# A change to a kernel

A Trainium2 kernel in raw Bass. Each change is traced through the code before it is run; then its result is given, and at the end why.

## The inputs

From the reference program:

~~~python
kernel_name = 'mk_gps_d2_gnn_r8_85b6b7'
~~~

The reference program's inputs, by name, type and shape:

~~~text
x: float32 [1250, 768]
src: int32 [20000]
dst: int32 [20000]
L0_gnn_W: float32 [768, 768]
L0_gnn_b: float32 [768]
L0_mix_proj: float32 [256, 64]
L0_mix_ln1_g: float32 [768]
L0_mix_ln1_b: float32 [768]
L0_mix_ln2_g: float32 [768]
L0_mix_ln2_b: float32 [768]
L0_mix_W1: float32 [768, 384]
L0_mix_b1: float32 [384]
L0_mix_W2: float32 [384, 768]
L0_mix_b2: float32 [768]
L0_ffn_router_w: float32 [8, 768]
L0_ffn_w_fc: float32 [8, 768, 384]
L0_ffn_b_fc: float32 [8, 384]
L0_ffn_w_proj: float32 [8, 384, 768]
L0_ffn_b_proj: float32 [8, 768]
L1_gnn_W1: float32 [768, 256]
L1_gnn_a_src1: float32 [4, 64]
L1_gnn_a_dst1: float32 [4, 64]
L1_gnn_b1: float32 [256]
L1_gnn_W2: float32 [256, 256]
L1_gnn_a_src2: float32 [1, 256]
L1_gnn_a_dst2: float32 [1, 256]
L1_gnn_b2: float32 [256]
L1_gnn_Wm1: float32 [256, 256]
L1_gnn_bm1: float32 [256]
L1_gnn_Wm2: float32 [256, 768]
L1_gnn_bm2: float32 [768]
L1_mix_w_qkv: float32 [768, 2304]
L1_mix_w_proj: float32 [768, 768]
L1_mix_ln_in_g: float32 [768]
L1_mix_ln_in_b: float32 [768]
L1_mix_ln_out_g: float32 [768]
L1_mix_ln_out_b: float32 [768]
L1_ffn_Wg: float32 [768, 4]
L1_ffn_bg: float32 [4]
L1_ffn_W1: float32 [4, 768, 384]
L1_ffn_b1: float32 [4, 384]
L1_ffn_W2: float32 [4, 384, 768]
L1_ffn_b2: float32 [4, 768]
~~~

## The kernel

This version passes the check below. Parts that the changes do not touch are left out, as marked.

~~~python
from contextlib import ExitStack
import concourse.bass as bass
from concourse import mybir
F32 = mybir.dt.float32
BF16 = mybir.dt.bfloat16
F16 = mybir.dt.float16
I32 = mybir.dt.int32
U32 = mybir.dt.uint32
U16 = mybir.dt.uint16
ALU = mybir.AluOpType
ACT = mybir.ActivationFunctionType
AX = mybir.AxisListType
N, D = 1250, 768
PT = 125
NT = N // PT
KD = D // 128
HALF = D // 2
CHUNKS = ((0, 500), (500, 500), (1000, 250))
E = 20000
EC = E // PT
EPER = 5
EGROUP = EPER * PT
EGROUPS = 42
# ... lines 24 to 26 left out
HEADS0, DH0, M0 = 12, 64, 256
# ... lines 28 to 34 left out
SC0 = DH0 ** -0.25
NEG = -1e30
SLOTS = 4
class Chain:
    def __init__(self, eng, sem, base=0):
        self.eng, self.sem, self.base, self.n = eng, sem, base, 0
    def __call__(self, ins):
        self.n += 1
        ins.then_inc(self.sem, 1)
        self.eng.wait_ge(self.sem, self.base + self.n)
class Kit:
    def sem(self, name):
        self.sems.append(self.nc.alloc_semaphore(name=name))
        return self.sems[-1]
    def lasting_sem(self, name):
        return self.nc.alloc_semaphore(name=name)
# ... lines 51 to 60 left out
            def _(pool):
                for lo, hi in runs:
                    pool.sem_clear(range(lo, hi + 1))
# ... lines 64 to 67 left out
BOTH = 16 * len(PARTS)
def send(eng, out, in_, done):
    for p in PARTS:
        eng.dma_start(out[p], in_[p]).then_inc(done, 16)
def rows_of(dram):
    return dram.rearrange("(t p) d -> p t d", p=PT)
def chunks_of(dram):
    return dram.rearrange("(k p) n -> p k n", p=128)
def spread(dram, n):
    return dram.rearrange("(a n) -> a n", a=1).to_broadcast([PT, n])
def setup(nc, k, a):
    zeroed, made = k.sem("zeroed"), k.sem("made")
    with nc.Block() as block:
        @block.sync
        def _(sp):
            for i, loaded in enumerate(k.x_loaded):
                send(sp, k.X[:, 2 * i:2 * i + 2, :], rows_of(a["x"])[:, 2 * i:2 * i + 2, :], loaded)
# ... lines 85 to 104 left out
class Follow:
    def __init__(self, steps, load=None, act=None, dve=None, tail=None, finish=None, pool=None):
        self.steps, self.load, self.act, self.dve, self.tail, self.finish = steps, load, act, dve, tail, finish
        self.pool = pool
def later_bank(k, t, width=D):
    return k.PS[0:PT, 4 + 2 * (t % 2):6 + 2 * (t % 2), 0:width // 2]
def row_steps(k, W, w_loaded, ready, freed, width=D):
# ... lines 112 to 122 left out
def layernorm(nc, k, name, src, dst, gain=None, shift=None, spare=None, fold=False, follow=None, stats_made=None, pieces=None):
    stats, aggregated, deviation, inverse = (k.sem(f"{name}_{s}") for s in ("stats", "aggr", "std", "rstd"))
    normal, turned, stored, steps, loaded = (k.sem(f"{name}_{s}") for s in ("normal", "turned", "stored", "steps", "affine"))
    spared, squared, summed = (k.sem(f"{name}_{s}") for s in ("spared", "squared", "summed"))
    rows_affine = gain is not None and not fold
    with ExitStack() as ctx:
        st = stats_made if stats_made is not None else ctx.enter_context(nc.sbuf_tensor(f"{name}_st", [PT, NT, 2, 6], F32))
        mv = ctx.enter_context(nc.sbuf_tensor(f"{name}_mv", [PT, NT, 2], F32))
        std = ctx.enter_context(nc.sbuf_tensor(f"{name}_sd", [PT, NT], F32))
        rstd = ctx.enter_context(nc.sbuf_tensor(f"{name}_rs", [PT, NT], F32))
        gb = ctx.enter_context(nc.sbuf_tensor(f"{name}_gb", [PT, 2, D], F32)) if rows_affine else None
        gc = ctx.enter_context(nc.sbuf_tensor(f"{name}_gc", [128, 2, KD], F32)) if fold else None
# ... lines 135 to 235 left out
                def _(pool):
                    if spare is not None:
                        pool.memset(spare[0][:, :, :, DH0:DH0 + 1], 1.0).then_inc(spared, 1)
                    if follow is not None and follow.pool is not None:
                        follow.pool(pool)
# ... lines 241 to 256 left out
def turn_and_mlp(nc, k, name, src, dst, mlp, route, load_more):
    turned, stored = k.sem(f"{name}_turned"), k.sem(f"{name}_stored")
# ... lines 259 to 261 left out
        def _(sp):
            with nc.allow_non_contiguous_dma(reason="one bias value per partition"):
                mlp.load(sp)
                route.load(sp)
            load_more(sp)
            route.keep(sp)
            mlp.arrived(sp)
# ... lines 269 to 323 left out
def rows_product(pe, k, lhs, rhs, chunks, width, ready, freed, base=0):
    for t in range(NT):
        if t >= 2:
            pe.wait_ge(freed, base + t - 1)
# ... lines 328 to 335 left out
def halves(ap):
    return ap.rearrange("p (a n) -> p a n", a=2)
class EdgePlaces:
    def __init__(self, nc, k, a, ctx):
        sb = lambda n, sh, d=F32: ctx.enter_context(nc.sbuf_tensor(n, sh, d))
        self.k, self.a = k, a
        self.loaded, self.steps, self.filled, self.cleared = (
            k.sem(f"edges_{n}") for n in ("loaded", "steps", "filled", "cleared"))
        self.raw, self.ends = sb("edges_raw", [PT, 2, EC], I32), sb("edges_f", [PT, 2, EC])
# ... lines 345 to 351 stand in the diff
    def clear(self, sp):
        sp.wait_ge(self.loaded, 2 * BOTH)
        sp.wait_ge(self.filled, 1)
        send(sp, self.k.edge_list.rearrange("(p n) o -> p (n o)", p=PT), self.fill, self.cleared)
        sp.wait_ge(self.cleared, BOTH)
    def vector(self, dve):
        k, ends, firsts, past, tile = self.k, self.ends, self.firsts, self.past, self.tile
        dve.memset(self.fill[:], (PT + 1) * WORD).then_inc(self.filled, 1)
        link = Chain(dve, self.steps)
        dve.wait_ge(self.loaded, 2 * BOTH)
        link(dve.tensor_copy(ends[:], self.raw[:]))
        link(dve.tensor_scalar(firsts[:], k.iota[:, 1:NT], float(PT), None, ALU.mult))
        link(dve.tensor_tensor(past[:], ends[:, 0, :].rearrange("p (c o) -> p c o", o=1).to_broadcast([PT, EC, NT - 1]),
                               firsts[:].rearrange("p (o j) -> p o j", o=1).to_broadcast([PT, EC, NT - 1]), ALU.is_ge))
        link(dve.tensor_reduce(tile[:], past[:], AX.X, ALU.add))
        link(dve.scalar_tensor_tensor(out=ends[:, 0, :], in0=tile[:], scalar=-float(PT), in1=ends[:, 0, :],
                                      op0=ALU.mult, op1=ALU.add))
# ... lines 369 to 382 stand in the diff
        k.sem(f"count_{s}") for s in ("split", "iota", "zeroed", "hot", "counted", "kept", "added"))
    stats, aggregated, deviation, inverse, normal, turned, stored = (
        k.sem(f"ln2_{s}") for s in ("stats", "aggr", "std", "rstd", "normal", "turned", "stored"))
    weights, made, hidden, out, taken, biases, steps, rested = (
        k.sem(f"ffn0_{s}") for s in ("weights", "made", "hidden", "out", "taken", "biases", "steps", "rested"))
    k.features_back = k.lasting_sem("features_back")
    RING, UPS = 2 * EPER, 3 * KF
    with ExitStack() as ctx:
        sb = lambda n, sh, d=F32: ctx.enter_context(nc.sbuf_tensor(n, sh, d))
        A, B, G = sb("ffn0_w1", [128, KD, F0]), sb("ffn0_w2", [128, KF, D]), sb("ffn0_h", [128, KF, N])
        ba, bb, gb, gc = sb("ffn0_b1", [128, KF]), sb("ffn0_b2", [PT, D]), sb("gcn_b", [PT, D]), sb("ln2_gc", [128, 2, KD])
        st, mv = sb("ln2_st", [PT, NT, 2, 6]), sb("ln2_mv", [PT, NT, 2])
        std, rstd, H = sb("ln2_sd", [PT, NT]), sb("ln2_rs", [PT, NT]), sb("ln2_H", [PT, 3, D])
        parts, ends = sb("edge_parts", [PT, 2, EGROUPS * EPER], U32), sb("edge_ends", [PT, 2, EGROUPS * EPER])
        iota, part = sb("iota_nodes", [PT, N], F16), sb("count_part", [PT, 2, N], U16)
        hd, hs = sb("dst_hot", [PT, RING, N], BF16), sb("src_hot", [PT, RING, PT], BF16)
        bank = lambda p, n: k.PS[0:PT, 4 + p % 4, 0:n]
        with nc.Block() as block:
# ... lines 401 to 413 left out
            def _(pool):
                pool.iota(iota[:], pattern=[[1, N]], base=0, channel_multiplier=0,
                          allow_small_or_imprecise_dtypes=True).then_inc(iotas, 1)
                pool.memset(k.CT[:].rearrange("p t n -> p (t n)").bitcast(F32), 0.0).then_inc(zeroed, 1)
            @block.tensor
            def _(pe):
                def count(g):
# ... lines 421 to 476 left out
            def _(act):
# ... lines 478 to 499 left out
                act.activation(std[:].rearrange("p (t o) -> p t o", o=1), mv[:, :, 1:2], ACT.Sqrt,
                               bias=k.ln_eps[0:PT, :]).then_inc(deviation, 1)
# ... lines 502 to 515 left out
            def _(dve):
# ... lines 517 to 523 left out
                def add(g):
# ... lines 525 to 528 left out
                    rows = k.CT[:, bass.ds(tile, 1), :].rearrange("p o n -> p (o n)")
# ... lines 530 to 539 left out
                def take(t):
                    dve.wait_ge(out, t + 1)
                    dve.wait_ge(rested, t + 1)
                    dve.tensor_tensor(halves(k.X[:, t, :]), pair_bank(k, t), halves(k.X[:, t, :]), ALU.add).then_inc(taken, 1)
# ... lines 544 to 571 left out
                dve.tensor_tensor(bb[:], bb[:], gb[:], ALU.add).then_inc(steps, 1)
                dve.wait_ge(steps, 1)
# ... lines 574 to 585 left out
                    if t:
                        take(t - 1)
                add(EGROUPS - 2)
                add(EGROUPS - 1)
                take(NT - 1)
                dve.wait_ge(added, EGROUPS)
# ... lines 592 to 628 stand in the diff
        k.sem(f"gcn_{s}") for s in ("deg", "root", "dinv", "evens", "odds", "summed", "added"))
    HS = k.XN
    with ExitStack() as ctx:
        total = ctx.enter_context(nc.sbuf_tensor("gcn_total", [PT, N], U16))
        wide = ctx.enter_context(nc.sbuf_tensor("gcn_wide", [PT, N], F32))
        block_of = ctx.enter_context(nc.sbuf_tensor("gcn_block", [PT, 2, NT, PT], F32))
        root = ctx.enter_context(nc.sbuf_tensor("gcn_root", [PT, NT], F32))
        dinv = ctx.enter_context(nc.sbuf_tensor("gcn_dinv", [PT, NT], F32))
        with nc.Block() as block:
            @block.sync
            def _(sp):
                route.load(sp)
                sp.wait_ge(looped, NT)
                send(sp, k.counts, k.CT, saved)
                route.keep(sp, load_more)
                sp.wait_ge(saved, BOTH)
# ... lines 645 to 733 left out
    loaded, turned, copied = (k.sem(f"proj_{s}") for s in ("loaded", "turned", "copied"))
    with ExitStack() as ctx:
        sb = lambda n, sh: ctx.enter_context(nc.sbuf_tensor(n, sh, F32))
        H, squares, pdup = sb("H", [PT, NT, D]), sb("squares", [PT, 2, D]), sb("pdup", [128, 2, 2, DH0])
        def load(sp):
            pv = a["L0_mix_proj"].rearrange("(c p) d -> p c d", p=128)
            for j in range(2):
                sp.dma_start(pdup[:, :, j, :], pv).then_inc(loaded, 16)
            sp.wait_ge(loaded, 32)
        def steps(pe, t):
            if t == NT - 1:
                pe.wait_ge(loaded, 32)
                for c in range(2):
                    mm = pe.transpose(k.PS[:, 7, c * 128:(c + 1) * 128],
                                      pdup[:, c, :, :].rearrange("p a d -> p (a d)"), k.ident[:])
                mm.then_inc(turned, 1)
# ... lines 750 to 758 left out
def favor(nc, k, a, background=None):
# ... lines 760 to 764 left out
        sb = lambda n, sh: ctx.enter_context(nc.sbuf_tensor(n, sh, F32))
        HV, htp, eps, proj, DG = k.HV, sb("fav_htp", [128, 2, N]), sb("fav_eps", [128, 1]), k.proj, k.DG
# ... lines 767 to 782 left out
                def _(pool):
                    background(pool)
            @block.sync
            def _(sp):
                sp.wait_ge(k.edges_placed, 16 * EC)
                send(sp, k.WORDS, k.edge_list.rearrange("(g p c) o -> p g (c o)", p=PT, c=EPER), k.words_loaded)
# ... lines 789 to 989 left out
        sb = lambda n, sh: ctx.enter_context(nc.sbuf_tensor(f"{name}_{n}", sh, F32))
        self.k, self.weights, self.func, self.src, self.chunks = k, (w1, b1, w2, b2), func, src, chunks
        self.loaded, self.made, self.stored, self.out, self.added, self.rested = (
            k.sem(f"{name}_{s}") for s in ("loaded", "hidden", "stored", "out", "added", "rested"))
        self.outs = hidden // 128
        self.A, self.B = sb("w1", [128, chunks, hidden]), sb("w2", [128, self.outs, D])
        self.ba, self.bb, self.G = sb("b1", [128, self.outs]), sb("b2", [PT, D]), sb("h", [128, self.outs, N])
    def load(self, sp):
        w1, b1, w2, b2 = self.weights
        sp.dma_start(self.A[:], chunks_of(w1)).then_inc(self.loaded, 16)
        sp.dma_start(self.ba[:], b1.rearrange("(k p) -> p k", p=128)).then_inc(self.loaded, 16)
        sp.dma_start(self.B[:], chunks_of(w2)).then_inc(self.loaded, 16)
        send(sp, self.bb, spread(b2, D), self.loaded)
# ... lines 1003 to 1041 left out
class RowRouter:
    TURN, SCORE = 4, 6
    def __init__(self, nc, k, name, gate, gate_bias, experts, top, transposed, ctx):
        sb = lambda n, sh, d=F32: ctx.enter_context(nc.sbuf_tensor(f"{name}_{n}", sh, d))
        self.k, self.gate, self.gate_bias, self.experts, self.top = k, gate, gate_bias, experts, top
        self.transposed = transposed
        self.gr, self.G, self.bg = sb("gr", [experts, D]), sb("G", [128, KD, experts]), sb("bg", [PT, experts])
        self.Z, self.F, self.L8 = sb("Z", [PT, 2, D]), sb("F", [128, 2, KD, PT]), sb("L8", [8, PT])
        self.mv, self.std, self.rstd = sb("mv", [PT, NT, 2]), sb("std", [PT, NT]), sb("rstd", [PT, NT])
# ... lines 1051 to 1053 left out
            k.sem(f"{name}_{n}") for n in ("loaded", "gates", "counted", "aggr", "std", "rstd", "normal", "turned",
                                           "stored", "scored", "copied", "back", "padded", "logits", "best", "chosen"))
        self.kept = [k.sem(f"{name}_kept{i}") for i in range(2)]
        self.loads = 16 * (1 + (gate_bias is not None))
    def load(self, sp):
        if self.transposed:
            sp.dma_start(self.gr[:], self.gate).then_inc(self.loaded, 16)
        else:
            sp.dma_start(self.G[:], chunks_of(self.gate)).then_inc(self.loaded, 16)
        if self.gate_bias is not None:
            sp.dma_start(self.bg[:], spread(self.gate_bias, self.experts)).then_inc(self.loaded, 16)
    def keep(self, sp, also=None):
# ... lines 1066 to 1165 left out
    def finish(self, dve):
# ... lines 1167 to 1169 left out
        if self.top == 2:
            dve.tensor_tensor(k.weight[:, 1, :].rearrange("p (t o) -> p t o", o=1), M8[:, :, 1:2], M8[:, :, 0:1],
                              ALU.subtract).then_inc(self.chosen, 1)
def statistics(dve, k, t):
    for h in range(2):
        dve.bn_stats(k.ST[:, t, h, :], k.X[:, t, h * HALF:(h + 1) * HALF]).then_inc(k.counted, 1)
class Bins:
    def __init__(self, nc, k, name, ids, columns, bins, group, groups, POS, BG, bank, ctx):
        sb = lambda n, sh, d=F32: ctx.enter_context(nc.sbuf_tensor(f"{name}_{n}", sh, d))
        self.k, self.ids, self.columns, self.bins, self.group, self.groups = k, ids, columns, bins, group, groups
        self.POS, self.BG, self.bank = POS, BG, bank
        self.steps, self.counted, self.summed, self.read, self.positioned = (
            k.sem(f"{name}_{s}") for s in ("steps", "counted", "summed", "read", "positioned"))
        self.most = -(-columns * PT // group)
        self.hot, self.scan, self.zero = (sb(n, [PT, bins, columns]) for n in ("hot", "scan", "zero"))
        self.base, self.own, self.ng, self.cum, self.off = (sb(n, [PT, bins]) for n in ("base", "own", "ng", "cum", "off"))
        self.sums = sb("sums", [PT, 2, bins])
# ... lines 1187 to 1199 stand in the diff
        link(dve.tensor_tensor(hot[:], ids.rearrange("p (o c) -> p o c", o=1).to_broadcast([PT, bins, columns]),
                               over_cols(k.iota[:, 0:bins]), ALU.is_equal))
        link(dve.tensor_tensor_scan(flat(scan[:]), flat(hot[:]), flat(zero[:]), 0.0, ALU.add, ALU.add))
        link(dve.memset(base[:], 0.0))
        link(dve.tensor_copy(base[:, 1:bins].rearrange("p (b o) -> p b o", o=1),
                             scan[:, 0:bins - 1, columns - 1:columns]))
# ... lines 1206 to 1211 stand in the diff
        link(dve.tensor_scalar(more[:], k.iota[:, 0:most].rearrange("p (o j) -> p o j", o=1)
                               .to_broadcast([PT, bins, most]), float(group), None, ALU.mult))
        link(dve.tensor_tensor(more[:], tot.rearrange("p (b o) -> p b o", o=1)
                               .to_broadcast([PT, bins, most]), more[:], ALU.is_gt))
        link(dve.tensor_reduce(ng[:], more[:], AX.X, ALU.add))
        link(dve.tensor_tensor_scan(cum[:], ng[:], zero[:, 0, 0:bins], 0.0, ALU.add, ALU.add))
        link(dve.tensor_tensor(off[:], cum[:], ng[:], ALU.subtract))
        link(dve.tensor_scalar(off[:], off[:], float(group), -1.0, ALU.mult, ALU.add))
        link(dve.tensor_tensor(off[:], off[:], base[:], ALU.subtract))
        link(dve.tensor_tensor(off[:], off[:], before, ALU.add))
        link(dve.tensor_tensor(scan[:], scan[:], over_cols(off[:]), ALU.add))
        link(dve.tensor_tensor(scan[:], scan[:], hot[:], ALU.mult))
# ... lines 1224 to 1230 stand in the diff
        link(dve.tensor_tensor(late[:], k.iota[:, 0:groups].rearrange("p (g o) -> p g o", o=1)
                               .to_broadcast([PT, groups, bins]),
                               cum[:].rearrange("p (o b) -> p o b", o=1).to_broadcast([PT, groups, bins]),
                               ALU.is_ge))
        link(dve.tensor_reduce(bg[:], late[:], AX.X, ALU.add))
        link(dve.tensor_scalar(BG, bg[:], float(bins - 1), None, ALU.min))
    def tensor(self, pe):
        k, bins = self.k, self.bins
        pe.wait_ge(self.counted, 1)
        pe.matmul(k.PS[0:PT, self.bank, 0:bins], k.before[:], self.own[:], start=True, stop=True)
        pe.matmul(k.PS[0:PT, self.bank, 64:64 + bins], k.ones[0:PT, 0:PT], self.own[:], start=True, stop=True)\
            .then_inc(self.summed, 1)
        pe.wait_ge(self.read, 1)
class SlotList:
    READY = 3
    def __init__(self, k, name, place, columns, groups, top, LT, TG, bank, hot, room):
        self.k, self.place, self.columns, self.groups, self.top = k, place, columns, groups, top
        self.LT, self.TG, self.bank, self.hot = LT, TG, bank, hot
        self.steps, self.lanes, self.valued, self.listed, self.taken, self.ready = (
            k.sem(f"{name}_{s}") for s in ("steps", "lanes", "valued", "listed", "taken", "ready"))
        cut = lambda lo, n, w: room[:, lo:lo + n * w].rearrange("p (c g) -> p c g", g=w)
        past, own = columns * (groups + 1), columns * groups
        self.past, self.own = cut(0, columns, groups + 1), cut(past, columns, groups)
# ... lines 1254 to 1257 left out
    def vector(self, dve):
        k, columns, groups, top = self.k, self.columns, self.groups, self.top
        past, own, value, hot, pos = self.past, self.own, self.value, self.hot, self.place
        starts, rest = self.starts[:, 0:groups + 1], self.rest[:, 0:columns]
        link = Chain(dve, self.steps)
# ... lines 1263 to 1267 left out
        link(dve.scalar_tensor_tensor(out=rest, in0=rest, scalar=-float(PT), in1=pos, op0=ALU.mult, op1=ALU.add))
# ... lines 1269 to 1285 left out
    def take(self, dve):
        k, groups, spare, nodes = self.k, self.groups, self.spare[:, 0:self.groups], self.nodes[:, 0:self.groups]
        link = Chain(dve, self.taken)
# ... lines 1289 to 1291 left out
        link(dve.scalar_tensor_tensor(out=nodes, in0=listed[:, groups:2 * groups], scalar=float(PT), in1=nodes,
                                      op0=ALU.mult, op1=ALU.add))
# ... lines 1294 to 1305 left out
def experts_mlp(nc, k, name, b1, w2, b2, experts, top, W1, w1_loaded, W2, w2_loaded, out):
    columns = top * NT
    groups = top * NT + experts - 1
    assert groups % 2 == 1
    LT, TG, BU, BG = k.LT[:, 0:groups], k.TG[:, 0:groups], k.BU[:, 0:groups], k.BG[:, 0:groups]
# ... lines 1311 to 1318 left out
    with ExitStack() as ctx:
        sb = lambda n, sh: ctx.enter_context(nc.sbuf_tensor(f"{name}_{n}", sh, F32))
        ids = sb("ids", [PT, top, NT])
# ... lines 1322 to 1326 left out
        XT, GT = cut(first, 2 * D, KD, PT), cut(first, 2 * D + KD * PT, KF, PT)
        Y, BR, HB = cut(second, 0, 2, D), cut(second, 2 * D, 2, D), second[:, 4 * D:4 * D + F0]
        XR = sb("XR", [PT, 2, D]) if top == 1 else None
        place = Bins(nc, k, f"{name}_bin", ids[:].rearrange("p j t -> p (j t)"), columns, experts, PT, groups, None, BG,
                     7, ctx)
# ... lines 1332 to 1335 left out
            def _(sp):
                with nc.allow_non_contiguous_dma(reason="one bias value per partition"):
                    for e in range(experts):
                        sp.dma_start(ba[:, e, :], b1[e, :].rearrange("(k p) -> p k", p=128)).then_inc(s["b"], 16)
                load_experts(sp, w2, W2, w2_loaded, experts)
                sp.wait_ge(s["b"], 16 * experts)
                for i in range(2):
                    sp.wait_ge(placed[i], done(groups - 1 - (groups - 1 - i) % 2))
# ... lines 1344 to 1534 left out
            def _(sp):
                made = k.y_rows.rearrange("(j t p) d -> p t j d", j=2, p=PT)
                for t in range(NT):
                    send(sp, YG[:, t, :, :], made[:, t, :, :], got[t])
            @block.scalar
            def _(act):
                act.activation(w1, w1, ACT.Exp).then_inc(raised, 1)
# ... lines 1542 to 1572 left out
    loaded, made, stored, one, vectors, sums = (
        k.sem(f"ft2_{s}") for s in ("loaded", "made", "stored", "one", "vectors", "sums"))
    with ExitStack() as ctx:
        W = ctx.enter_context(nc.sbuf_tensor("ft2_W", [128, 2, HID], F32))
# ... lines 1577 to 1579 left out
            def _(sp):
                sp.dma_start(W[:], chunks_of(a["L1_gnn_W2"])).then_inc(loaded, 16)
                load_vectors(sp, av, a["L1_gnn_a_src2"], a["L1_gnn_a_dst2"], vectors)
                sp.wait_ge(loaded, 16)
                sp.wait_ge(vectors, 32)
            @block.gpsimd
            def _(pool):
                pool.memset(hx[:, :, :, HID:HID + 1], 1.0).then_inc(one, 1)
            @block.tensor
            def _(pe):
                pe.wait_ge(loaded, 16)
                for t in range(NT):
                    if t >= 2:
                        pe.wait_ge(stored, t - 1)
                    for c in range(2):
                        mm = pe.matmul(k.PS[0:PT, t % 2, 0:HID], GT[:, c, t * PT:(t + 1) * PT], W[:, c, :],
                                       start=(c == 0), stop=(c == 1))
                    mm.then_inc(made, 1)
            @block.scalar
            def _(act):
                for t in range(NT):
                    act.wait_ge(made, t + 1)
                    act.activation(hx[:, t, 0, 0:HID], k.PS[0:PT, t % 2, 0:HID], ACT.Copy).then_inc(stored, 1)
                    peaks.make(act, t)
            @block.vector
            def _(dve):
                dve.wait_ge(vectors, 32)
                for t in range(NT):
                    dve.wait_ge(stored, t + 1)
                    dot_heads(dve, k, sums, hx, t, av, tmp, AS, AD, 1, HID)
                    dve.wait_ge(sums, 4 * t + 4)
                    peaks.take(dve, t)
class Peaks:
    def __init__(self, k, name, heads, AS, RUN, absent, far):
        self.k, self.heads, self.AS, self.RUN, self.absent, self.far = k, heads, AS, RUN, absent, far
        self.made, self.run = k.sem(f"{name}_absent"), k.sem(f"{name}_run")
# ... lines 1616 to 1632 left out
        sb = lambda n, sh, d=F32: ctx.enter_context(nc.sbuf_tensor(f"{name}_{n}", sh, d))
        self.nc, self.k, self.name, self.heads, self.AS, self.AD = nc, k, name, heads, AS, AD
# ... lines 1635 to 1647 left out
                def _(pool):
                    pool.memset(k.sel[:], 0.0).then_inc(zeroed, 1)
                    pool.wait_ge(zeroed, 1)
                    pool.affine_select(out=k.sel[:], in_=k.sel[:], compare_op=ALU.not_equal, fill=1.0, base=0,
                                       pattern=[[-1, 8], [0, PT]], channel_multiplier=1).then_inc(chosen, 1)
                    pool.wait_ge(chosen, 1)
# ... lines 1654 to 1771 left out
                def take(h):
                    act.wait_ge(s["sum"], NT * (h + 1))
                    if h:
                        act.wait_ge(normal, h)
                    for b, (lo, n) in enumerate(CHUNKS):
                        ins = act.activation(sums[:, lo:lo + n], ACC[:, b, 0:n], ACT.Copy)
                    ins.then_inc(taken, 1)
# ... lines 1779 to 1832 left out
            def _(sp):
                sp.dma_start(bb[:], spread(bias, HID)).then_inc(loaded, 16)
                sp.wait_ge(loaded, 16)
# ... lines 1836 to 1848 left out
            def _(act):
                for q in range(parts):
                    for t in range(NT):
                        g.exps(act, P1, P2, q * NT + t, 0, t, q * span, span)
# ... lines 1853 to 2025 left out
            def _(pool):
                for t in range(NT):
                    pool.wait_ge(s["vf"], t + 1)
                    if t == 0:
                        pool.tensor_copy(kvS[:], kv[:, 0, :]).then_inc(s["kv"], 1)
                    else:
                        pool.wait_ge(s["kv"], t)
                        pool.tensor_tensor(kvS[:], kvS[:], kv[:, t % 2, :], ALU.add).then_inc(s["kv"], 1)
            @block.scalar
            def _(act):
                for t in range(NT):
                    act.wait_ge(s["q"], t + 1)
                    act.activation(sq[:], pair_bank(k, t), ACT.Square, accum_out=ss[:, t:t + 1]).then_inc(s["qs"], 1)
                    act.wait_ge(s["qs"], t + 1)
                    act.activation(rn[:, t:t + 1], ss[:, t:t + 1], ACT.Sqrt).then_inc(s["qr"], 1)
# ... lines 2041 to 2062 left out
def mixer_out(nc, k, a, st, peaks, far):
    loaded, made, added, back, fars = (k.sem(f"lin_{n}") for n in ("wp", "y", "added", "counts_back", "far"))
    with ExitStack() as ctx:
        W = ctx.enter_context(nc.sbuf_tensor("lin_Wp", [128, KD, D], F32))
        def load(sp):
            sp.dma_start(W[:], chunks_of(a["L1_mix_w_proj"])).then_inc(loaded, 16)
            send(sp, k.CT, k.counts, back)
# ... lines 2070 to 2083 left out
        layernorm(nc, k, "lno", k.XN, k.XN, a["L1_mix_ln_out_g"], a["L1_mix_ln_out_b"], fold=True, stats_made=st,
                  follow=Follow(row_steps(k, W, (loaded, 16), made, added), load=load, act=absent, dve=add,
                                tail=arrived))
def experts_layer(nc, k, name, experts, top, b1, w2, b2, W1, w1_loaded, out):
    with nc.sbuf_tensor(f"{name}_W2", [128, experts, KF, D], F32) as W2:
# ... lines 2089 to 2092 left out
def norm_room(nc, k, c, part):
    k.XN = c.enter_context(nc.sbuf_tensor(f"XN_{part}", [PT, NT, D], F32))
    k.FT = c.enter_context(nc.sbuf_tensor(f"FT_{part}", [128, KD, N], F32))
def program(nc, a, out):
    with ExitStack() as ctx:
# ... lines 2098 to 2112 left out
        with nc.Block() as block:
            @block.vector
            def _(dve):
                dve.memset(k.ln_eps[:], LN_EPS).then_inc(epsd, 1)
        k.x_loaded = [k.sem(f"x_loaded{i}") for i in range(NT // 2)]
        setup(nc, k, a)
        def first_weights(c, name, experts, side):
            return (c.enter_context(nc.sbuf_tensor(f"{name}_W1", [128, experts, KD, F0], F32, side=side)),
                    k.lasting_sem(f"{name}_w1_loaded"))
        rows, counts, last = ExitStack(), ExitStack(), ExitStack()
        with ExitStack() as ce:
            k.KEY, k.EPOS = (ce.enter_context(nc.sbuf_tensor(n, [PT, EC], U32)) for n in ("KEY", "EPOS"))
            k.ETILE = ce.enter_context(nc.sbuf_tensor("ETILE", [PT, EGROUPS], I32))
            k.WORDS = ce.enter_context(nc.sbuf_tensor("edge_words", [PT, EGROUPS, EPER], U32))
# ... lines 2127 to 2141 stand in the diff
        with ExitStack() as cw:
            W1, w1_loaded = first_weights(cw, "moe0", EXP0, "left")
            with rows, counts, ExitStack() as c2:
                route = RowRouter(nc, k, "moe0_rt", a["L0_ffn_router_w"], None, EXP0, 2, True, c2)
                def load_expert(sp, t):
                    if t < EXP0:
                        sp.dma_start(W1[:, t, :, :], chunks_of(a["L0_ffn_w_fc"][t, :, :])).then_inc(w1_loaded, 16)
                gcn(nc, k, a, load_expert, route)
            experts_layer(nc, k, "moe0", EXP0, 2, a["L0_ffn_b_fc"], a["L0_ffn_w_proj"], a["L0_ffn_b_proj"], W1, w1_loaded, None)
        with ExitStack() as c1:
            norm_room(nc, k, c1, "layer1")
            with ExitStack() as c2:
                hx = c2.enter_context(nc.sbuf_tensor("hx1", [PT, NT, HEADS1, HID // HEADS1 + 1], F32))
                AS, AD = (c2.enter_context(nc.sbuf_tensor(n, [PT, NT, HEADS1], F32)) for n in ("AS", "AD"))
                st = c2.enter_context(nc.sbuf_tensor("mixed_stats", [PT, NT, 2, 6], F32))
                linear_mixer(nc, k, a, st, hx, AS, AD)
                k.CT = c2.enter_context(nc.sbuf_tensor("CTb", [PT, NT, N], U16))
                RUN = c2.enter_context(nc.sbuf_tensor("RUN", [PT, HEADS1, N], F32))
                slots = c2.enter_context(nc.sbuf_tensor("absent", [PT, 2, N], BF16))
                k.sel = c2.enter_context(nc.sbuf_tensor("sel", [8, 8, PT], F32))
                far = c2.enter_context(nc.sbuf_tensor("far", [PT, 1], F32))
# ... lines 2163 to 2167 left out
                sums, tmp = spent[0:width + 1, 0:N], spent[0:width, N:2 * N]
# ... lines 2169 to 2187 left out
def kernel(**inputs):
# ... lines 2189 to 2198 left out
    Kit.rows_dram = nc.dram_tensor("normal_rows", (N, D), F32, kind="Internal").ap()
    Kit.x_rows = nc.dram_tensor("x_rows", (N, D), F32, kind="Internal").ap()
    Kit.y_rows = nc.dram_tensor("y_rows", (2 * N, D), F32, kind="Internal").ap()
    Kit.edge_list = nc.dram_tensor("edge_list", (EGROUPS * EGROUP, 1), U32, kind="Internal").ap()
    Kit.features = nc.dram_tensor("gcn_features", (N, D), F32, kind="Internal").ap()
    Kit.counts = nc.dram_tensor("counts", (PT, NT, N), U16, kind="Internal").ap()
# ... lines 2205 to 2207 left out
~~~

## The check

Each version is built for the chip and then run in the instruction-level simulator with its race detector on. The run must end, and the outputs must be finite and agree with the reference within bounds. A version can fail by a data race, a semaphore race, a deadlock, NaN or inf, wrong values, a read of memory that it has not written, or a refusal by the build. The simulator fills memory that was never written with NaN and refuses most reads of bytes that still belong to an earlier tile.

## Change 1, to the kernel above

~~~diff
--- before.py
+++ after.py
@@ -345,7 +345,7 @@
         self.firsts, self.past, self.tile = (sb("tile_firsts", [PT, NT - 1]), sb("edges_past", [PT, EC, NT - 1]),
                                              sb("edges_tile", [PT, EC]))
         self.fill = sb("edge_fill_words", [PT, EPER * EGROUPS], U32)
-        self.bins = Bins(nc, k, "edge_bin", self.tile[:], EC, NT, EGROUP, EGROUPS, k.EPOS[:], k.ETILE[:], 4, ctx)
+        self.bins = Bins(nc, k, "edge_bin", self.tile[:], EC, NT, EGROUP, EGROUPS, k.EPOS[:], k.ETILE[:], 6, ctx)
     def load(self, sp):
         send(sp, self.raw[:, 0, :], self.a["src"].rearrange("(p c) -> p c", c=EC), self.loaded)
         send(sp, self.raw[:, 1, :], self.a["dst"].rearrange("(p c) -> p c", c=EC), self.loaded)
@@ -369,14 +369,13 @@
         link(dve.scalar_tensor_tensor(out=ends[:, 1, :], in0=ends[:, 0, :], scalar=float(WORD),
                                       in1=ends[:, 1, :], op0=ALU.mult, op1=ALU.add))
         link(dve.tensor_copy(k.KEY[:], ends[:, 1, :]))
-        self.bins.vector(dve)
-        self.bins.owners(dve)
-SCATTERED = (30, 60, EC)
+        self.bins.count(dve)
+SCATTERED = (40, EC)
 def scatter_edges(pool, k, part):
     for c in range(SCATTERED[part - 1] if part else 0, SCATTERED[part]):
         pool.indirect_dma_start(out=k.edge_list, out_offset=bass.IndirectOffsetOnAxis(ap=k.EPOS[:, c:c + 1], axis=0),
                                 in_=k.KEY[:, c:c + 1], in_offset=None).then_inc(k.edges_placed, 16)
-    if part == 2:
+    if part == 1:
         pool.wait_ge(k.edges_placed, 16 * EC)
 def ffn_and_counts(nc, k, a):
     split, iotas, zeroed, hot, counted, kept, added = (
@@ -592,37 +591,168 @@
                 dve.wait_ge(taken, NT)
 DOWN_COUNTS = tuple(range(25 + 2 * t, 27 + 2 * t) for t in range(7)) + tuple(range(39 + t, 40 + t) for t in range(3))
 assert DOWN_COUNTS[-1][-1] == EGROUPS - 1
-def normal_and_features(nc, k, a):
-    loaded, made, stored, kept = (k.sem(f"gcn_{s}") for s in ("w", "made", "stored", "kept"))
+SQUARES = {5: (0, 1), 6: (2, 3), 7: (4, 5), 8: (6, 7), 9: (8, 9)}
+def opening(nc, k, a):
+    stats, aggregated, root0, root1, small, normal, turned, stored = (
+        k.sem(f"ln0_{s}") for s in ("stats", "aggr", "root0", "root1", "small", "normal", "turned", "stored"))
+    weights, made, taken = (k.sem(f"features_{s}") for s in ("weights", "made", "taken"))
+    kept = [k.sem(f"features_kept{i}") for i in range(2)]
+    folds, affine, gained, rows, plain, squared, summed, ones = (
+        k.sem(f"heads_{s}") for s in ("folds", "affine", "gained", "rows", "plain", "squared", "summed", "ones"))
+    loaded, proj_turned, copied = (k.sem(f"proj_{s}") for s in ("loaded", "turned", "copied"))
+    k.edges_placed = k.lasting_sem("edges_placed")
     with ExitStack() as ctx:
-        HS = ctx.enter_context(nc.sbuf_tensor("HS_made", [PT, NT, D], F32))
-        W = ctx.enter_context(nc.sbuf_tensor("gcn_W", [128, KD, D], F32))
+        sb = lambda n, sh: ctx.enter_context(nc.sbuf_tensor(f"open_{n}", sh, F32))
+        W, HS, F = sb("W", [128, KD, D]), sb("HS", [PT, 4, D]), sb("F", [128, 2, KD, PT])
+        st, mv, std0, std1, r0, r01 = sb("st", [PT, NT, 2, 6]), sb("mv", [PT, NT, 2]), *(
+            sb(n, [PT, NT]) for n in ("std0", "std1", "r0", "r01"))
+        gc, gb, squares, pdup = sb("gc", [128, 2, KD]), sb("gb", [PT, 2, D]), sb("squares", [PT, 2, D]), sb("pdup", [128, 2, 2, DH0])
         edges = EdgePlaces(nc, k, a, ctx)
-        product = row_steps(k, W, (loaded, 16), made, stored)
-        def load(sp):
-            sp.dma_start(W[:], chunks_of(a["L0_gnn_W"])).then_inc(loaded, 16)
-            edges.load(sp)
-        def steps(pe, t):
-            if t == 4:
-                pe.wait_ge(stored, t - 1)
-                edges.bins.tensor(pe)
-            product(pe, t)
-        def save(sp):
-            edges.clear(sp)
-            for i in range(0, NT, 2):
-                sp.wait_ge(stored, i + 2)
-                send(sp, rows_of(k.features)[:, i:i + 2, :], HS[:, i:i + 2, :], kept)
-            sp.wait_ge(kept, BOTH * NT // 2)
-        def take(act, t):
-            act.wait_ge(made, t + 1)
-            act.activation(halves(HS[:, t, :]), later_bank(k, t), ACT.Copy).then_inc(stored, 1)
-        def scatter(pool):
-            pool.wait_ge(edges.cleared, BOTH)
-            pool.wait_ge(edges.bins.positioned, 1)
-            scatter_edges(pool, k, 0)
-        k.edges_placed = k.lasting_sem("edges_placed")
-        layernorm(nc, k, "ln0", k.X, k.XN, pieces=k.x_loaded,
-                  follow=Follow(steps, load=load, act=take, tail=save, finish=edges.vector, pool=scatter))
+        col = lambda ap: ap.rearrange("p (t o) -> p t o", o=1)
+        by_head = lambda ap: ap.rearrange("p (h d) -> p h d", d=DH0)
+        pair = lambda t: k.PS[0:PT, 2 + 2 * (t % 2):4 + 2 * (t % 2), 0:HALF]
+        with nc.Block() as block:
+            @block.sync
+            def _(sp):
+                edges.load(sp)
+                sp.dma_start(W[:], chunks_of(a["L0_gnn_W"])).then_inc(weights, 16)
+                with nc.allow_non_contiguous_dma(reason="one gain or shift per partition"):
+                    for i, v in enumerate(("L0_mix_ln1_g", "L0_mix_ln1_b")):
+                        sp.dma_start(gc[:, i, :], a[v].rearrange("(k p) -> p k", p=128)).then_inc(folds, 16)
+                for i, v in enumerate(("L0_mix_ln1_g", "L0_mix_ln1_b")):
+                    send(sp, gb[:, i, :], spread(a[v], D), affine)
+                for j in range(2):
+                    sp.dma_start(pdup[:, :, j, :], a["L0_mix_proj"].rearrange("(c p) d -> p c d", p=128)).then_inc(loaded, 16)
+                edges.clear(sp)
+                for i in range(NT // 2):
+                    sp.wait_ge(taken, 2 * i + 2)
+                    send(sp, rows_of(k.features)[:, 2 * i:2 * i + 2, :], HS[:, 2 * (i % 2):2 * (i % 2) + 2, :], kept[i % 2])
+                sp.wait_ge(kept[0], BOTH * 3)
+                sp.wait_ge(kept[1], BOTH * 2)
+            @block.gpsimd
+            def _(pool):
+                pool.memset(k.HV[:, :, :, DH0:DH0 + 1], 1.0).then_inc(ones, 1)
+                pool.wait_ge(edges.cleared, BOTH)
+                pool.wait_ge(edges.bins.positioned, 1)
+                scatter_edges(pool, k, 0)
+            @block.tensor
+            def _(pe):
+                def features(t):
+                    if t == 0:
+                        pe.wait_ge(weights, 16)
+                    if t >= 2:
+                        pe.wait_ge(taken, t - 1)
+                    for h in range(2):
+                        for c in range(KD):
+                            mm = pe.matmul(pair(t)[:, h, :], F[:, t % 2, c, :], W[:, c, h * HALF:(h + 1) * HALF],
+                                           start=(c == 0), stop=(c == KD - 1))
+                    mm.then_inc(made, 1)
+                for t in range(NT):
+                    pe.wait_ge(normal, t + 1)
+                    if t >= 1:
+                        pe.wait_ge(stored, t)
+                    for c in range(KD):
+                        mm = pe.transpose(k.PS[:, c // 3, (c % 3) * PT:(c % 3 + 1) * PT],
+                                          k.XN[:, t, c * 128:(c + 1) * 128], k.ident[0:PT, 0:PT])
+                    mm.then_inc(turned, 1)
+                    if t >= 1:
+                        features(t - 1)
+                    if t == 2:
+                        edges.bins.tensor(pe)
+                    if t == 5:
+                        pe.wait_ge(loaded, 32)
+                        for c in range(2):
+                            mm = pe.transpose(k.PS[:, 7, c * 128:(c + 1) * 128],
+                                              pdup[:, c, :, :].rearrange("p a d -> p (a d)"), k.ident[:])
+                        mm.then_inc(proj_turned, 1)
+                features(NT - 1)
+            @block.scalar
+            def _(act):
+                def take(t):
+                    act.wait_ge(made, t + 1)
+                    if t >= 4 and t % 2 == 0:
+                        act.wait_ge(kept[t // 2 % 2], BOTH * (t // 4))
+                    act.activation(halves(HS[:, t % 4, :]), pair(t), ACT.Copy, scale=std1[:, t:t + 1]).then_inc(taken, 1)
+                act.wait_ge(aggregated, NT)
+                act.activation(col(std0[:]), mv[:, :, 1:2], ACT.Sqrt, bias=k.ln_eps[0:PT, :]).then_inc(root0, 1)
+                act.wait_ge(small, 3)
+                act.activation(std1[:], r01[:], ACT.Sqrt, bias=k.ln_eps[0:PT, :]).then_inc(root1, 1)
+                act.wait_ge(folds, 32)
+                act.wait_ge(root1, 1)
+                for t in range(NT):
+                    act.wait_ge(turned, t + 1)
+                    if t >= 2:
+                        act.wait_ge(made, t - 1)
+                    act.activation(F[:, t % 2].rearrange("p (a b) n -> p a b n", a=2),
+                                   k.PS[:, 0:2, 0:3 * PT].rearrange("p a (b n) -> p a b n", b=3), ACT.Copy)
+                    for c in range(KD):
+                        ins = act.activation(k.FT[:, c, t * PT:(t + 1) * PT],
+                                             k.PS[:, c // 3, (c % 3) * PT:(c % 3 + 1) * PT],
+                                             ACT.Identity, bias=gc[:, 1, c:c + 1], scale=gc[:, 0, c:c + 1])
+                    ins.then_inc(stored, 1)
+                    if t >= 1:
+                        take(t - 1)
+                    for i in SQUARES.get(t, ()):
+                        act.wait_ge(rows, i + 1)
+                        if i >= 2:
+                            act.wait_ge(summed, i - 1)
+                        act.activation(by_head(squares[:, i % 2, :]), k.HV[:, i, :, 0:DH0], ACT.Square).then_inc(squared, 1)
+                take(NT - 1)
+            @block.vector
+            def _(dve):
+                def heads(t):
+                    dve.tensor_tensor(k.HV[:, t, :, 0:DH0], by_head(k.XN[:, t, :]), by_head(gb[:, 0, :]), ALU.mult)\
+                        .then_inc(gained, 1)
+                    dve.wait_ge(gained, t + 1)
+                    dve.tensor_tensor(k.HV[:, t, :, 0:DH0], k.HV[:, t, :, 0:DH0], by_head(gb[:, 1, :]), ALU.add)\
+                        .then_inc(rows, 1)
+                    dve.wait_ge(turned, t + 1)
+                    dve.tensor_scalar(k.XN[:, t, :], k.X[:, t, :], mv[:, t, 0:1], r0[:, t:t + 1],
+                                      ALU.subtract, ALU.mult).then_inc(plain, 1)
+                def sums(t):
+                    dve.wait_ge(squared, t + 1)
+                    dve.tensor_reduce(k.DG[:, t, :], by_head(squares[:, t % 2, :]), AX.X, ALU.add).then_inc(summed, 1)
+                for t in range(NT):
+                    if t % 2 == 0:
+                        dve.wait_ge(k.x_loaded[t // 2], BOTH)
+                    for h in range(2):
+                        dve.bn_stats(st[:, t, h, :], k.X[:, t, h * HALF:(h + 1) * HALF]).then_inc(stats, 1)
+                dve.wait_ge(stats, 2 * NT)
+                for t in range(NT):
+                    dve.bn_aggr(mv[:, t, :], st[:, t, :, :]).then_inc(aggregated, 1)
+                link = Chain(dve, small)
+                dve.wait_ge(aggregated, NT)
+                dve.wait_ge(root0, 1)
+                link(dve.reciprocal(r0[:], std0[:]))
+                link(dve.tensor_tensor(col(r01[:]), mv[:, :, 1:2], col(r0[:]), ALU.mult))
+                link(dve.tensor_tensor(r01[:], r01[:], r0[:], ALU.mult))
+                dve.wait_ge(root1, 1)
+                link(dve.tensor_tensor(r01[:], std0[:], std1[:], ALU.mult))
+                link(dve.reciprocal(r01[:], r01[:]))
+                for t in range(NT):
+                    dve.tensor_scalar(k.XN[:, t, :], k.X[:, t, :], mv[:, t, 0:1], r01[:, t:t + 1],
+                                      ALU.subtract, ALU.mult).then_inc(normal, 1)
+                edges.vector(dve)
+                dve.wait_ge(normal, NT)
+                dve.wait_ge(affine, 2 * BOTH)
+                heads(0)
+                edges.bins.put(dve)
+                edges.bins.owners(dve)
+                dve.memset(k.proj[:], 0.0).then_inc(copied, 1)
+                for t in range(1, 7):
+                    heads(t)
+                for t in range(7, NT):
+                    heads(t)
+                    sums(t - 7)
+                dve.wait_ge(proj_turned, 1)
+                dve.wait_ge(copied, 1)
+                for j in range(2):
+                    half = slice(DH0 * j, DH0 * (j + 1))
+                    dve.tensor_copy(k.proj[half, j, :], k.PS[half, 7, 0:M0]).then_inc(copied, 1)
+                for t in range(NT - 7, NT):
+                    sums(t)
+                dve.wait_ge(summed, NT)
+                dve.tensor_scalar(k.DG[:], k.DG[:], 0.5 * SC0 * SC0, None, ALU.mult).then_inc(summed, 1)
 def gcn(nc, k, a, load_more, route):
     looped, totalled, opened, saved = (k.sem(f"gcn_{s}") for s in ("looped", "totalled", "opened", "saved"))
     degreed, rooted, inverted, evens, odds, summed, added = (
@@ -1187,13 +1317,12 @@
         self.more, self.late, self.place, self.bg = (sb("more", [PT, bins, self.most]), sb("late", [PT, groups, bins]),
                                                      sb("place", [PT, columns]), sb("bg", [PT, groups]))
     def vector(self, dve):
-        k, ids, columns, bins, group, groups, most = (
-            self.k, self.ids, self.columns, self.bins, self.group, self.groups, self.most)
-        hot, scan, zero, base, own, ng, cum, off = (
-            self.hot, self.scan, self.zero, self.base, self.own, self.ng, self.cum, self.off)
-        more, place, POS = self.more, self.place, self.POS
-        before, tot = self.sums[:, 0, :], self.sums[:, 1, :]
-        link = Chain(dve, self.steps)
+        self.count(dve)
+        self.put(dve)
+    def count(self, dve):
+        k, ids, columns, bins, hot, scan, zero, base, own = (
+            self.k, self.ids, self.columns, self.bins, self.hot, self.scan, self.zero, self.base, self.own)
+        self.link = link = Chain(dve, self.steps)
         flat = lambda ap: ap.rearrange("p b c -> p (b c)")
         over_cols = lambda ap: ap.rearrange("p (b o) -> p b o", o=1).to_broadcast([PT, bins, columns])
         link(dve.memset(zero[:], 0.0))
@@ -1206,6 +1335,12 @@
         link(dve.tensor_tensor(own[:].rearrange("p (b o) -> p b o", o=1), scan[:, :, columns - 1:columns],
                                base[:].rearrange("p (b o) -> p b o", o=1), ALU.subtract))
         dve.nop().then_inc(self.counted, 1)
+    def put(self, dve):
+        k, columns, bins, group, most, link = self.k, self.columns, self.bins, self.group, self.most, self.link
+        hot, scan, zero, base, ng, cum, off = self.hot, self.scan, self.zero, self.base, self.ng, self.cum, self.off
+        more, place, POS = self.more, self.place, self.POS
+        before, tot = self.sums[:, 0, :], self.sums[:, 1, :]
+        over_cols = lambda ap: ap.rearrange("p (b o) -> p b o", o=1).to_broadcast([PT, bins, columns])
         dve.wait_ge(self.summed, 1)
         link(dve.tensor_copy(self.sums[:], k.PS[0:PT, self.bank, 0:128].rearrange("p (a b) -> p a b", a=2)[:, :, 0:bins]))
         dve.nop().then_inc(self.read, 1)
@@ -1224,7 +1359,6 @@
         link(dve.tensor_reduce(place[:], scan[:].rearrange("p b c -> p c b"), AX.X, ALU.add))
         if POS is not None:
             dve.tensor_copy(POS, place[:]).then_inc(self.positioned, 1)
-        self.link = link
     def owners(self, dve):
         k, bins, groups, link = self.k, self.bins, self.groups, self.link
         cum, late, bg, BG = self.cum, self.late, self.bg, self.BG
@@ -2127,15 +2261,14 @@
             k.XN = rows.enter_context(nc.sbuf_tensor("XN_layer0", [PT, NT, D], F32, side="right"))
             with ExitStack() as c1:
                 k.FT = c1.enter_context(nc.sbuf_tensor("FT_layer0", [128, KD, N], F32))
-                normal_and_features(nc, k, a)
                 with ExitStack() as c2:
                     k.HV = c2.enter_context(nc.sbuf_tensor("HV", [PT, NT, HEADS0, DH0 + 1], F32))
                     k.proj = c2.enter_context(nc.sbuf_tensor("proj", [128, 2, M0], F32))
                     k.DG = c2.enter_context(nc.sbuf_tensor("DG", [PT, NT, HEADS0], F32))
-                    normal_heads(nc, k, a)
+                    opening(nc, k, a)
                     k.recycle()
                     k.words_loaded = k.sem("words_loaded")
-                    favor(nc, k, a, background=lambda pool: scatter_edges(pool, k, 2))
+                    favor(nc, k, a, background=lambda pool: scatter_edges(pool, k, 1))
                 k.CT = counts.enter_context(nc.sbuf_tensor("CT", [PT, NT, N], U16, side="right"))
                 ffn_and_counts(nc, k, a)
         k.recycle()
~~~

### Trace

1. The diff in order.
- `EdgePlaces`: the bins bank moves from 4 to 6.
- `EdgePlaces.vector` ends at `bins.count`. `SCATTERED` becomes `(40, EC)`, and the last scatter part is 1.
- `normal_and_features` is replaced by `opening`. It holds W, HS (4 slots), F (2 slots), st, mv, std0, std1, r0, r01, gc, gb, squares (2 slots) and pdup. It uses PSUM banks 0-1 (transposes), 2-5 (products), 6 (bins) and 7 (proj). Its semaphores are normal, turned, stored, made, taken, rows, squared, summed and others.
- `Bins.vector` is split into `count` and `put`; `self.link` is now set in `count`.
- `program` calls `opening` once, after HV, proj and DG are allocated, and favor scatters part 1.

2. Bins split. `count` makes `Chain(dve, self.steps)` and stores it; `put` reads `link = self.link`, so n carries on. `put` uses hot, scan, zero, base, ng, cum, off, more, place, POS, before, tot and `over_cols`, and each is bound. `own` is written in `count` and read by PE after `counted`. `owners` reads `self.link`, set earlier. `vector` still runs both parts for `experts_mlp`. The names resolve.

3. Scatter. Part 0 covers columns 0..39 in `opening`; part 1 covers `SCATTERED[0]`=40 to 159, then waits `16 * EC`. All 160 columns are issued once. Part 0 waits `edges.cleared` and `positioned`; KEY was written through the link chain before `count`, whose completion precedes `positioned`. This closes on those waits.

4. PSUM banks. Is bank 6 shared? `pair(t)` covers 2-3 for even t and 4-5 for odd; transposes take `c // 3`, banks 0 and 1; proj takes 7. Within bank 6 the two bins groups use columns 0:10 and 64:74, each a single matmul, so a cleared bit costs nothing. For banks 0-1, PE waits `stored >= t`, which is the last ACT read; ACT completes in FIFO order. For `pair`, PE waits `taken >= t-1`. No collision appears.

5. XN reuse. DVE `heads(t)` reads the normalized XN, then waits `turned >= t+1` before overwriting XN with the plain version, so PE has read it. HV's first write is followed by `wait_ge(gained, t+1)`. The XN overwrite follows a wait on PE, and DVE's own earlier read of XN is covered by the same `wait_ge(gained, t+1)`. The HS ring: at t=4 ACT waits `kept[0] >= BOTH`, at t=6 `kept[1] >= BOTH`, at t=8 `kept[0] >= 2*BOTH`; these match the sends of pairs 0, 1 and 2. Sound.

6. F ring. At t=2 ACT waits `made >= 1`, which covers features(0), the last reader of slot 0. PE features(t-1) runs after `stored >= t`, hence after F was written. Sound.

7. Start of the run. DVE does stats, roots, ten `normal`, then `edges.vector`, ending with `counted`. PE does t=0 and t=1; at t=2 it reaches `edges.bins.tensor` with `turned` 3. DVE `heads(0)` needs `turned >= 1`, `put` needs `summed` of the bins, then PE gets `read`. No cycle there. Does ACT block meanwhile? At t=3 it waits `turned >= 4`, which comes once PE is released.

8. Middle, t=5. ACT increments `stored` to 6, does take(4), then SQUARES[5]=(0, 1): it waits `rows >= 1` and `rows >= 2`. DVE heads(0) and heads(1) supply these with `turned` 2 in hand. `squared` becomes 2. PE at t=5 also transposes pdup after `loaded`; nothing there waits on ACT.

9. t=6. PE has `stored` 6, transposes, `turned` becomes 7, and features(5) waits `taken >= 4`, already met. ACT stores (`stored` 7) and does take(5). SQUARES[6]=(2, 3) follows. For i=2 it waits `rows >= 3` and `summed >= 1`. Can DVE deliver this? DVE's `for t in range(7, NT)` runs heads(7), which waits `turned >= 8`. PE t=7 needs `stored >= 7`, already there, so `turned` becomes 8; sums(0) waits `squared >= 1` and raises `summed` to 1. i=2 proceeds, `squared` 3.

10. i=3 in the same ACT iteration. `act.wait_ge(summed, i - 1)` asks for `summed >= 2`. The second increment comes from sums(1), issued by DVE only after heads(8). heads(8) contains `dve.wait_ge(turned, t + 1)`, so `turned >= 9`. The ninth increment is PE's t=8 transpose, behind `pe.wait_ge(stored, t)`, so `stored >= 8`. The eighth `stored` is ACT's t=7 iteration, which stands behind the i=3 wait of t=6.

11. Is there another source for any link? `stored` is raised once per ACT iteration, so it stands at 7 after t=6. `summed` is raised only in `sums` and once after all sums. `turned` is raised once per PE t: 8 after t=7. Could the DVE sequence pass heads(8) early? Its XN overwrite and everything behind it, sums(1) included, follow that wait in the queue. The cycle ACT -> DVE -> PE -> ACT is closed and depends on no timing.

12. PE's other work at t=7: features(6) waits `taken >= 5`, and take(4) is done, so PE goes on to t=8 and stops at `stored >= 8`. ACT never reaches t=7. All three engines stop; SP also stops in the features loop, since `taken` halts at 6 and pair 3 needs 8.

13. Space, in bytes per partition. X 30720, XN 30720, FT 30000, HV 31200, proj 2048, DG 480 give 125168. KEY, EPOS, ETILE and WORDS add 2288, giving 127456. W 18432, HS 12288 and F 6000 give 164176. st, mv and four small tiles add 720; gc, gb, squares and pdup add 13360, giving 178256. EdgePlaces' own tiles add 9836, giving 188092. Bins adds 19200 + 280 + 1280 + 1680 + 640 + 168 = 23248, giving 211340. The Trainium skill's SBUF page puts the usable room at about 208 KiB, 212992, so 1652 are left.

14. The constants ident, before, ones, iota and ln_eps need at least 512 + 500 + 500 + 168 + 4 = 1684 if each is a separate F32 tile. That would exceed the approximate limit by a few dozen bytes. Their allocations and the scratch size are in omitted lines, so a refusal cannot be established; it remains a real risk that would come before the run.

15. Weighing. The wait cycle at SQUARES[6], i=3, is certain on every schedule once the kernel is built. The space total is tight but undecided. The forecast is that the version stops with ACT waiting for `summed >= 2`, DVE for `turned >= 9` and PE for `stored >= 8`.

Verdict before the run: it deadlocks (chance of passing: 3 in 100).

### Result

The version was refused by the build.

~~~text
AssertionError: ran out of SBUF while allocating tensor edge_bin_more (dt.float32[125, 10, 32]); need 1280B, have 1040B (base=197584, top=198624)
  line 610, in opening: edges = EdgePlaces(nc, k, a, ctx)
  line 348, in __init__: self.bins = Bins(nc, k, "edge_bin", self.tile[:], EC, NT, EGROUP, EGROUPS, k.EPOS[:], k.ETILE[:], 6, ctx)
  line 1317, in __init__: self.more, self.late, self.place, self.bg = (sb("more", [PT, bins, self.most]), sb("late", [PT, groups, bins]),
  line 1308, in <lambda>: sb = lambda n, sh, d=F32: ctx.enter_context(nc.sbuf_tensor(f"{name}_{n}", sh, d))
~~~

## Trying a fix

The message stops at `edge_bin_more`: 1280 bytes wanted, 1040 left between `base=197584` and `top=198624`. After it come `late` 42*10*4=1680, `place` 160*4=640 and `bg` 168, so 3768 are needed and 2728 are missing, padding aside. The tiles that `opening` holds beside HV, proj and DG set it off, two `squares` slots of 3072 bytes among them. Steps 13 and 14 counted this room but left the refusal undecided. A repair must free 2728 bytes plus padding; one `squares` slot frees 3072 and leaves the product rings alone. Step 10's wait cycle lies behind the refusal. With one slot, square i needs `summed >= i`: square 1 needs `turned` 8, square 2 `turned` 9, square 3 and later `turned` 10. `SQUARES` must place them no earlier than t=6, 7 and 8.

~~~diff
--- before.py
+++ after.py
@@ -592,5 +592,5 @@
 DOWN_COUNTS = tuple(range(25 + 2 * t, 27 + 2 * t) for t in range(7)) + tuple(range(39 + t, 40 + t) for t in range(3))
 assert DOWN_COUNTS[-1][-1] == EGROUPS - 1
-SQUARES = {5: (0, 1), 6: (2, 3), 7: (4, 5), 8: (6, 7), 9: (8, 9)}
+SQUARES = {5: (0,), 6: (1,), 7: (2,), 8: (3, 4, 5), 9: (6, 7, 8, 9)}
 def opening(nc, k, a):
     stats, aggregated, root0, root1, small, normal, turned, stored = (
@@ -607,5 +607,5 @@
         st, mv, std0, std1, r0, r01 = sb("st", [PT, NT, 2, 6]), sb("mv", [PT, NT, 2]), *(
             sb(n, [PT, NT]) for n in ("std0", "std1", "r0", "r01"))
-        gc, gb, squares, pdup = sb("gc", [128, 2, KD]), sb("gb", [PT, 2, D]), sb("squares", [PT, 2, D]), sb("pdup", [128, 2, 2, DH0])
+        gc, gb, squares, pdup = sb("gc", [128, 2, KD]), sb("gb", [PT, 2, D]), sb("squares", [PT, D]), sb("pdup", [128, 2, 2, DH0])
         edges = EdgePlaces(nc, k, a, ctx)
         col = lambda ap: ap.rearrange("p (t o) -> p t o", o=1)
@@ -695,7 +695,7 @@
                     for i in SQUARES.get(t, ()):
                         act.wait_ge(rows, i + 1)
-                        if i >= 2:
-                            act.wait_ge(summed, i - 1)
-                        act.activation(by_head(squares[:, i % 2, :]), k.HV[:, i, :, 0:DH0], ACT.Square).then_inc(squared, 1)
+                        if i >= 1:
+                            act.wait_ge(summed, i)
+                        act.activation(by_head(squares[:]), k.HV[:, i, :, 0:DH0], ACT.Square).then_inc(squared, 1)
                 take(NT - 1)
             @block.vector
@@ -712,5 +712,5 @@
                 def sums(t):
                     dve.wait_ge(squared, t + 1)
-                    dve.tensor_reduce(k.DG[:, t, :], by_head(squares[:, t % 2, :]), AX.X, ALU.add).then_inc(summed, 1)
+                    dve.tensor_reduce(k.DG[:, t, :], by_head(squares[:]), AX.X, ALU.add).then_inc(summed, 1)
                 for t in range(NT):
                     if t % 2 == 0:
~~~

The room at `more` becomes 4112 bytes against 3768, so 344 remain for padding. Each square waits for the sum that last read the slot. ACT raises `stored` to 7, 8 and 9 before the squares that need `turned` 8, 9 and 10, so no cycle is left; squares 4 to 9 need only sums behind heads(9). The risks are a fault in left-out lines and one in `favor` or the recycling of semaphores that the refusal hid. Chance of passing: 77 in 100.

The patched version failed with a data race.

~~~text
RaceCondition: Single-core race (core 0)
WRITE(open_F) without proper synchronization with prior op READ(open_F) which is PE instruction #173, but this WRITE is only synchronized with PE instructions through #160.
Prior Instruction I-475 :  PE Matmult wait:S[features_taken]>=8 out=[dt.float32@PS_set+2048:[[4096, 125], [1, 384]]] in=[dt.float32@open_W_set:[[4608, 128], [1, 384]], dt.float32@open_F_set+750:[[1500, 128], [1, 125]]] start_tensor_calc=True stop_tensor_calc=False tile_size=(128, 128) tile_position=(0, 0) 
Current Instruction I-611 : ACT Activation wait:S[features_made]>=8 out=[dt.float32@open_F_set+750:[[1500, 128], [1, 750]]] in=[dt.float32@PS_set:[[4096, 128], [512, 2], [1, 375]], 0, 1, 0] func=ActivationFunctionType.Copy 
~~~

### A second try, on top of the first

The first try cured the refusal: the kernel was built and ran as far as tile 9 in ACT and PE. A fault that the refusal hid now shows, in lines that the first patch left alone. The prior operation is PE's matmul with `features_taken` at 8, so `features(9)`, reading `open_F` at 750, slot 1. The current one is ACT's copy with `features_made` at 8, its t=9 fill of that slot. PE read the slot before ACT filled it. Inside the loop `features(t - 1)` follows `pe.wait_ge(stored, t)`, as step 6 counted, so tiles 0 to 8 are covered. The closing `features(NT - 1)`, added by the change, follows only `stored >= 9`; `taken >= 8` speaks of `take(7)`. It needs `stored >= NT`, raised after the t=9 copy. The wait belongs on PE: ACT must write first. The closing `take(NT - 1)` already waits `made`.

~~~diff
--- before.py
+++ after.py
@@ -666,4 +666,5 @@
                                               pdup[:, c, :, :].rearrange("p a d -> p (a d)"), k.ident[:])
                         mm.then_inc(proj_turned, 1)
+                pe.wait_ge(stored, NT)
                 features(NT - 1)
             @block.scalar
~~~

`stored` reaches 10 in ACT's t=9 pass, which needs `turned >= 10` and `made >= 8`; PE has raised both before the new wait, so it adds no cycle. ACT's later `take(8)` needs `features(8)`, issued ahead of the wait, and squares 6 to 9 need only DVE sums. The F slot is then written before it is read. What remains at risk is the end of `opening`, the second scatter in `favor` and left-out lines. Chance of passing: 84 in 100.

The patched version passed the check.

The passing run confirms the first run's refusal and the unordered `F` slot as faults, and both are cured; no run tested the `SQUARES` hunk alone, and the patched version was not run on a chip. It gives up the second `squares` slot, so a square no longer overlaps the previous sum. "Squares 6 to 9 need only DVE sums" is false: `act.wait_ge(rows, i + 1)` holds them too, already served by `heads`. The first try's "squares 4 to 9 need only sums behind heads(9)" leaves out the same wait.

## Why change 1 failed

The deciding rule is the allocator's limit: every tile live at once must fit. It is consistent with the roughly 208 KiB usable that the Trainium skill's SBUF page gives. Before the change `normal_and_features` allocated `W`, `HS` and `EdgePlaces` and closed its scope ahead of `HV`, `proj` and `DG`; `squares` and `pdup` belonged to the later `normal_heads`. No phase held them all.

The second fault has its own rule: a reader on another engine must be ordered after the writer, by a wait, or a chain of waits, that counts an increment raised once the write is complete. `pe.wait_ge(stored, t)` does that for tile t - 1 inside the loop, because ACT raises `stored` after filling `F`. The call behind the loop had no such wait: `taken` counts copies out of the product banks, and none of the eight covers the last fill. With `pe.wait_ge(stored, NT)` the fill is ordered before the read.

On a chip. The build refuses this version, so no program exists and nothing reaches a chip.

The trace in hindsight. Step 14 went wrong. It found at least 1684 B of constants against the 1652 B left by step 13, then concluded "a refusal cannot be established", and step 15 ranked a run-time stop above a build refusal. The tile sums recount correctly at 211340 B. The message implies about 4380 B beyond them, if the 16 KiB scratch is counted as in step 13. Printed uses such as `k.ident[:]`, `k.before[:]`, `k.ones[0:PT, 0:PT]` and `k.iota[:, 0:groups]` already pointed past the limit.

The wait cycle of steps 9 to 11 recounts as real in the code, but no run met it. The patched version lacks it, since its `SQUARES` places each square after the `stored` that its sum depends on.

Step 6 is also false, as the second run showed: it carried the order inside the loop over to the `features(NT - 1)` behind it and ended with "Sound".

To carry over. When a change merges phases so that their tiles live together, add up every tile and each constant whose use is printed before tracing semaphores. If that lower bound already passes the usable SBUF, forecast the build refusal first, since it precedes any run-time fault. Then check the call that stands behind a pipelined loop by itself: it does not inherit the wait of a next iteration.
